# A change to a kernel

A Trainium2 kernel in raw Bass. Each change is traced through the code before it is run; then its result is given, and at the end why.

## The inputs

From the reference program:

~~~python
kernel_name = 'mk_gnn_resnorm_d4_gnn_r8_e02cb1'
~~~

The reference program's inputs, by name, type and shape:

~~~text
x: float32 [6250, 128]
src: int32 [206250]
dst: int32 [206250]
edge_attr_10: float32 [206250, 10]
edge_attr_32: float32 [206250, 32]
edge_attr_4: float32 [206250, 4]
edge_attr_64: float32 [206250, 64]
edge_weight: float32 [206250]
node_vec1: float32 [6250, 1]
L0_gnn_W: float32 [128, 128]
L0_gnn_a: float32 [256, 1]
L1_gnn_agg_W: float32 [128, 128]
L1_gnn_agg_b: float32 [128]
L1_gnn_W: float32 [256, 128]
L1_gnn_b: float32 [128]
L1_gnn_gamma: float32 [128]
L1_gnn_beta: float32 [128]
L2_gnn_W_fc1: float32 [10, 100]
L2_gnn_W_fc2: float32 [100, 128]
L2_gnn_W_sc0: float32 [32, 32]
L2_gnn_W_sc1: float32 [32, 32]
L2_gnn_W_l1_0: float32 [32, 32]
L2_gnn_W_l1_1: float32 [32, 32]
L2_gnn_W_l2_0: float32 [64, 32]
L2_gnn_W_l2_1: float32 [64, 32]
L2_gnn_W_alpha: float32 [64, 1]
L3_gnn_rad_w0: float32 [64, 256]
L3_gnn_rad_b0: float32 [256]
L3_gnn_rad_w1: float32 [256, 128]
L3_gnn_rad_b1: float32 [128]
L3_gnn_sph_w0: float32 [32, 256]
L3_gnn_sph_b0: float32 [256]
L3_gnn_sph_w1: float32 [256, 128]
L3_gnn_sph_b1: float32 [128]
L3_gnn_wq: float32 [128, 128]
L3_gnn_wk: float32 [128, 128]
L3_gnn_wv: float32 [128, 128]
~~~

## The kernel

This version passes the check below. Parts that the changes do not touch are left out, as marked.

~~~python
from contextlib import ExitStack
import concourse.bass as bass
import numpy as np
from concourse import mybir
f32 = mybir.dt.float32
bf16 = mybir.dt.bfloat16
i32 = mybir.dt.int32
i16 = mybir.dt.int16
ALU = mybir.AluOpType
ACT = mybir.ActivationFunctionType
AX = mybir.AxisListType
P = 128
# ... lines 13 to 15 left out
NW = -(-N // P)
NP = NW * P
PAD = NP - 1
T = 4
GE = T * P
S = 4
NI = -(-E // (S * GE))
NG = NI * S
# ... lines 24 to 26 left out
R = 7
# ... lines 28 to 30 left out
HID = 256
# ... lines 32 to 35 left out
class Steps:
    def __init__(self, eng, sem, base=0):
        self.eng, self.sem, self.base, self.n = eng, sem, base, 0
    def mark(self, ins):
        self.n += 1
        ins.then_inc(self.sem, 1)
    def wait(self):
        self.eng.wait_ge(self.sem, self.base + self.n)
    def do(self, ins):
        self.mark(ins)
        self.wait()
def over(ap, shape, axis):
    return ap.unsqueeze(axis).to_broadcast(shape)
def win(ap, w):
    return ap[:, bass.ds(w, 1), :].rearrange("p a f -> p (a f)")
def node_products(nc, c, name, ident, sources, weights, width, evacuate, bias=None):
    ns = len(sources)
    with ExitStack() as st:
        staged = st.enter_context(nc.sbuf_tensor(f"{name}_staged", [P, R, ns, P], f32))
        turned = st.enter_context(nc.sbuf_tensor(f"{name}_turned", [P, R, ns, P], f32))
        bank = st.enter_context(nc.psum_tensor(f"{name}_bank", [P, R, 4 * P], f32))
# ... lines 57 to 59 left out
        with nc.Block() as block:
            @block.vector
            def _(dve):
                with dve.Fori(0, NB) as i:
                    for j in range(R):
                        dve.wait_ge(turn_done, used + R * i + j + 1)
                        for n, source in enumerate(sources):
                            ins = nc.vector.tensor_copy(staged[:, j, n, :], source(R * i + j))
                        ins.then_inc(stage_done, 1)
            @block.tensor
            def _(pe):
# ... lines 71 to 74 left out
                with pe.Fori(0, NB) as i:
                    for j in range(R):
                        pe.wait_ge(stage_done, used + R * i + j + 1)
                        pe.wait_ge(out_done, used + R * i + j + 1)
                        for n in range(ns):
                            ins = nc.tensor.transpose(bank[:, j, n * P:(n + 1) * P], staged[:, j, n, :], ident)
                        ins.then_inc(turn_done, 1)
                    for j in range(R):
                        pe.wait_ge(copy_done, used + R + R * i + j + 1)
                        out = bank[:, j, 2 * P:2 * P + width]
                        for n in range(ns):
                            ins = nc.tensor.matmul(out, turned[:, j, n, :], weights[n], start=n == 0,
                                                   stop=bias is None and n == ns - 1)
                        if bias is not None:
                            ins = nc.tensor.matmul(out, bias[0], bias[1], start=False, stop=True)
                        ins.then_inc(product_done, 1)
            @block.scalar
            def _(act):
                if used == 0:
                    act.sem_inc(copy_done, R)
                if used == 0:
                    act.sem_inc(out_done, R)
# ... lines 97 to 104 left out
def layer_norm(nc, c, x, tmp, stat):
# ... lines 106 to 109 left out
    with nc.Block() as block:
        @block.vector
        def _(dve):
# ... lines 113 to 118 left out
            nc.vector.tensor_scalar(stat[:, 1], stat[:, 1], 1.0 / D, LN_EPS, ALU.mult, ALU.add).then_inc(var_ready, 1)
# ... lines 120 to 123 left out
        def _(act):
            act.wait_ge(var_ready, used + 1)
            nc.scalar.activation(stat[:, 0], stat[:, 1], ACT.Sqrt).then_inc(std_ready, 1)
def store(nc, c, pairs):
# ... lines 128 to 130 left out
        def _(sp):
            for dst, src in pairs:
                sp.dma_start(dst, src).then_inc(c.landed, 16)
            sp.wait_ge(c.landed, 16 * c.stores)
# ... lines 135 to 146 stand in the diff
def window_of(nc, first, j):
    return nc.s_assert_within(first + j, 0, NW - 1, skip_runtime_bounds_check_because="spans hold windows of real nodes")
class Sums:
    def __init__(self, nc, st, name, iota, keys, spans, acc, width, weight=None):
        self.iota, self.keys, self.spans, self.acc, self.weight = iota, keys, spans, acc, weight
        sem = nc.alloc_semaphore
        self.hot = st.enter_context(nc.sbuf_tensor(f"{name}_hot", [P, 2, T, P], f32))
        self.hot_x = st.enter_context(nc.sbuf_tensor(f"{name}_hot_x", [P, T, P], f32))
        part = st.enter_context(nc.psum_tensor(f"{name}_part", [P, 3, 512], f32))
        self.part, self.part_x = part[:, 0:2, 0:width], part[:, 2, 0:width]
# ... lines 157 to 159 left out
        self.added = sem(f"{name}_added")
        self.equal_done_x = sem(f"{name}_equal_done_x")
        self.hot_done_x = sem(f"{name}_hot_done_x")
        self.sums_done_x = sem(f"{name}_sums_done_x")
        self.added_x = sem(f"{name}_added_x")
def one_hot(nc, dve, c, hot, g, w, equal_done, count, hot_done):
    key = over(c.keys[:, bass.ds(g * T, T)], [P, T, P], 2)
    nodes = c.iota[:, bass.ds(w * P, P)].unsqueeze(1).to_broadcast([P, T, P])
    if c.weight is None:
        nc.vector.tensor_tensor(hot, nodes, key, ALU.is_equal).then_inc(hot_done, 1)
    else:
        nc.vector.tensor_tensor(hot, nodes, key, ALU.is_equal).then_inc(equal_done, 1)
        dve.wait_ge(equal_done, count)
        weight = over(c.weight[:, bass.ds(g * T, T)], [P, T, P], 2)
        nc.vector.tensor_tensor(hot, hot, weight, ALU.mult).then_inc(hot_done, 1)
def vector_hot(nc, dve, c, body, s, g):
    w = window_of(nc, body.first(s), 0)
    dve.wait_ge(c.sums_done, g + 1)
    one_hot(nc, dve, c, c.hot[:, s % 2], g, w, c.equal_done, g + 1, c.hot_done)
def vector_add(nc, dve, c, body, s, g):
    w = window_of(nc, body.first(s), 0)
# ... lines 181 to 214 stand in the diff
def tensor_sums_start(pe, c):
    pe.sem_inc(c.sums_done, 2)
    pe.sem_inc(c.sums_done_x, 1)
class EdgeMlp:
    NC = HID // P
    def __init__(self, nc, st, a, w_dram):
        def sb(name, shape, dt=f32):
            return st.enter_context(nc.sbuf_tensor(f"mlp_{name}", shape, dt))
        sem = nc.alloc_semaphore
        self.a, self.w_dram, NC = a, w_dram, self.NC
# ... lines 225 to 233 left out
        self.loaded = sem("mlp_loaded")
        self.feats_in = sem("mlp_feats_in")
        self.hid_sum = sem("mlp_hid_sum")
        self.hid_done = sem("mlp_hid_done")
# ... lines 238 to 244 stand in the diff
                 (self.b1[:, 0, :], a["rad_b1"].partition_broadcast(P)),
                 (self.b1[:, 1, :], a["sph_b1"].partition_broadcast(P))]
        with nc.Block() as block:
            @block.sync
            def _(sp):
                for to, of in loads:
# ... lines 251 to 257 stand in the diff
                pe.sem_inc(self.w_sum, 1)
            @block.scalar
            def _(act):
                act.sem_inc(self.hid_done, 2)
            @block.vector
            def _(dve):
                dve.wait_ge(self.loaded, 16 * len(loads))
                dve.sem_inc(self.w_taken, 1)
                nc.vector.tensor_tensor(self.b1[:, 0], self.b1[:, 0], self.b1[:, 1], ALU.add)
    def psum(self, nc, st, name):
        bank = st.enter_context(nc.psum_tensor(f"{name}_mlp", [P, 3, GE], f32))
        self.hid_ps, self.w_ps = bank[:, 0:2], bank[:, 2]
    def load(self, sp, u):
        sp.dma_start(self.rad[:], self.a["rad"][:, bass.ds(u * GE, GE)]).then_inc(self.feats_in, 16)
        sp.dma_start(self.sph[:], self.a["sph"][:, bass.ds(u * GE, GE)]).then_inc(self.feats_in, 16)
    def sync(self, sp, u):
        sp.wait_ge(self.hid_sum, 1 + 2 * self.NC * (u + 1))
# ... lines 275 to 282 stand in the diff
            pe.wait_ge(self.hid_done, 2 * self.NC * u + n + 1)
            w, of = (self.rad_w0, self.rad) if n < self.NC else (self.sph_w0, self.sph)
            m = n % self.NC
            nc.tensor.matmul(self.hid_ps[:, n % 2], w[:, m * P:(m + 1) * P], of[:], start=True, stop=True).then_inc(self.hid_sum, 1)
    def tensor_second(self, nc, pe, u, tiles):
        if 0 in tiles:
            pe.wait_ge(self.hid_done, 2 + 2 * self.NC * (u + 1))
            pe.wait_ge(self.w_taken, u + 1)
        for t in tiles:
            for n in range(2 * self.NC):
                ins = nc.tensor.matmul(self.w_ps[:, t * D:(t + 1) * D], self.hid[:, n, t * P:(t + 1) * P], self.w1[:, n, :],
                                       start=n == 0, stop=n == 2 * self.NC - 1)
        if T - 1 in tiles:
            ins.then_inc(self.w_sum, 1)
    def scalar(self, nc, act, u, chunks):
        if 0 in chunks:
            act.wait_ge(self.w_sum, u + 1)
        for n in chunks:
            act.wait_ge(self.hid_sum, 1 + 2 * self.NC * u + n + 1)
# ... lines 302 to 308 stand in the diff
    with ExitStack() as st:
        def sb(n, shape, dt=f32):
            return st.enter_context(nc.sbuf_tensor(f"{name}_{n}", shape, dt))
        sem = nc.alloc_semaphore
        c = Sums(nc, st, name, iota, keys, spans, acc, D + 1, weight)
        mlp.psum(nc, st, name)
        rows = sb("rows", [P, S, T, D + 1])
# ... lines 316 to 319 left out
        turn = sem(f"{name}_turn")
        gathered = [sem(f"{name}_gathered{s}") for s in range(S)]
        with nc.Block() as block:
            @block.sync
# ... lines 324 to 329 stand in the diff
                    for s in range(S):
                        if s in (0, 1):
                            mlp.scalar(nc, act, unit + i, range(2 * s, 2 * s + 2))
                        if not last:
# ... lines 334 to 341 left out
            def _(pool):
                with pool.Fori(0, NI) as i:
                    for s in range(S):
                        pool.wait_ge(staged, S * i + s + 1)
                        pool.wait_ge(rows_used, S * i + s + 1)
                        pool.sem_inc(turn, 1)
                        for t in range(T):
                            pool.indirect_dma_start(
                                rows[:, s, t, 0:D], None, table,
                                bass.IndirectOffsetOnAxis(ap=stage[:, s, t:t + 1], axis=0)).then_inc(gathered[s], 16)
            @block.vector
            def _(dve):
                nc.vector.memset(rows[:, :, :, D:D + 1], 1.0).then_inc(ones_set, 1)
                dve.sem_inc(rows_used, S)
                vector_sums_start(dve, c)
                def take(body, s, g):
                    vector_add(nc, dve, c, body, s, g)
                    dve.sem_inc(rows_used, 1)
# ... lines 360 to 390 left out
def gnn_kernel(nc, a, out):
    top = ExitStack()
    def dram(name, shape, dt=f32):
        return nc.dram_tensor(name, shape, dt).ap()
    def sb(st, name, shape, dt=f32):
        return st.enter_context(nc.sbuf_tensor(name, shape, dt))
    sem = nc.alloc_semaphore
    shared = Names()
    shared.ring = [sem(n) for n in ("stage_done", "turn_done", "copy_done", "product_done", "out_done")]
    shared.norm = [sem(n) for n in ("var_ready", "std_ready")]
    shared.landed = sem("landed")
    shared.own = Steps(nc.vector, sem("vector_steps_done"))
    shared.ring_uses = shared.norm_uses = shared.stores = 0
# ... lines 404 to 410 left out
    with top:
        iota = sb(top, "iota", [P, NP])
        own_lane = sb(top, "own_lane", [P, 1])
        ident = sb(top, "ident", [P, P])
        x = sb(top, "x", [P, NW, D])
        src = sb(top, "src", [P, NT], i32)
        spans = []
# ... lines 418 to 423 stand in the diff
        keys = sb(top, "keys", [P, NT])
        mlp_scope = ExitStack()
        mlp = EdgeMlp(nc, mlp_scope, a, w_dram)
        L0 = ExitStack()
        before = sb(L0, "before", [P, P])
        ones = sb(L0, "ones", [P, P])
        s_nodes = sb(L0, "s_nodes", [P, NW, 2])
# ... lines 431 to 441 left out
            def _(sp):
                loads = [(x[:], a["x"]), (src[:], a["src_tiles"]),
                         (dst[:], a["dst_tiles"]), (w0[:], a["L0_W"]), (a0[:], a["L0_a"]),
                         (w_ext[:, 0:D], a["L0_WT"])]
                for to, of in loads:
                    sp.dma_start(to, of).then_inc(loaded, 16)
                sp.wait_ge(loaded, 16 * len(loads))
            @block.gpsimd
            def _(pool):
                nc.gpsimd.iota(iota[:], pattern=[[1, NP]], base=0, channel_multiplier=0,
                               allow_small_or_imprecise_dtypes=True).then_inc(pool_steps, 1)
                nc.gpsimd.iota(own_lane[:], pattern=[[0, 1]], base=0, channel_multiplier=1,
                               allow_small_or_imprecise_dtypes=True).then_inc(pool_steps, 1)
            @block.vector
            def _(dve):
                dve.wait_ge(pool_steps, 2)
                nc.vector.tensor_scalar(ident[:], iota[:, 0:P], own_lane[:], None, ALU.is_equal)
                nc.vector.tensor_scalar(before[:], iota[:, 0:P], own_lane[:], None, ALU.is_gt)
                nc.vector.memset(ones[:], 1.0)
        with ExitStack() as st:
# ... lines 462 to 467 left out
            with nc.Block() as block:
                @block.sync
                def _(sp):
                    with sp.Fori(0, NB) as i:
                        for j in range(R):
                            sp.wait_ge(wh_product, R * i + j + 1)
                            sp.dma_start(xt[:, j, :], a["xT"][:, bass.ds((R * i + j) * P, P)]).then_inc(xt_loaded[j], 16)
# ... lines 475 to 493 left out
                def _(dve):
                    dve.wait_ge(ext_ready, 1)
                    nc.vector.tensor_copy(w_ext[:, D:D + 2], ps[:, R, 0:2]).then_inc(ext_done, 1)
        rec = sb(L0, "rec", [P, NT, 3], i32)
        hi = sb(L0, "hi", [P, 2, NT])
        with ExitStack() as st:
# ... lines 500 to 505 left out
            count = sb(st, "count", [P, NW])
# ... lines 507 to 518 left out
            with nc.Block() as block:
# ... lines 520 to 528 left out
                def _(pool):
                    last = s_nodes[:, NW - 1, 1:2]
                    nc.gpsimd.affine_select(out=last, in_=last, compare_op=ALU.is_gt, fill=-1e30,
                                            base=N - (NW - 1) * P, pattern=[[0, 1]], channel_multiplier=-1)
                @block.tensor
                def _(pe):
                    pe.wait_ge(counted, 1)
                    nc.tensor.matmul(count_ps[:, 0, 0:NW], before[:], count[:], start=True, stop=True)
                    nc.tensor.matmul(count_ps[:, 1, 0:NW], ones[:], count[:], start=True, stop=True).then_inc(totals_done, 1)
                @block.vector
                def _(dve):
# ... lines 540 to 549 left out
                    dve.sem_inc(first_done, 1)
                    with dve.Fori(0, NW) as w:
                        dve.wait_ge(first_done, 1 + 2 * w)
                        nc.vector.tensor_scalar(mask[:], hi[:, 0, :], iota[:, bass.ds(w, 1)], None, ALU.is_equal).then_inc(first_done, 1)
                        dve.wait_ge(first_done, 1 + 2 * w + 1)
                        nc.vector.tensor_reduce(count[:, bass.ds(w, 1)], mask[:], AX.X, ALU.add).then_inc(first_done, 1)
                    dve.wait_ge(first_done, 1 + 2 * NW)
                    dve.sem_inc(counted, 1)
# ... lines 558 to 564 left out
                    dve.sem_inc(second_done, 1)
                    with dve.Fori(0, NW) as w:
                        dve.wait_ge(second_done, 1 + 3 * w)
                        nc.vector.tensor_scalar(mask[:], hi[:, 0, :], iota[:, bass.ds(w, 1)], None, ALU.is_equal).then_inc(second_done, 1)
                        dve.wait_ge(second_done, 1 + 3 * w + 1)
                        nc.vector.tensor_tensor_scan(running[:], ones_row[:], mask[:], offset[:, bass.ds(w, 1)], ALU.mult, ALU.add).then_inc(second_done, 1)
                        dve.wait_ge(second_done, 1 + 3 * w + 2)
                        dve.sem_inc(rank_turn, 1)
# ... lines 573 to 577 left out
                    own.mark(nc.vector.tensor_scalar(group4, spot, 9, 2, ALU.logical_shift_right, ALU.logical_shift_left))
                    own.do(nc.vector.tensor_scalar(tile, spot, T - 1, None, ALU.bitwise_and))
                    own.mark(nc.vector.tensor_tensor(group4, group4, tile, ALU.bitwise_or))
                    own.do(nc.vector.tensor_scalar(spot, spot, 2, P - 1, ALU.logical_shift_right, ALU.bitwise_and))
                    own.do(nc.vector.tensor_scalar(place[:], spot, float(NT), None, ALU.mult))
# ... lines 583 to 590 stand in the diff
            mlp.psum(nc, st, "score")
            pool_sent = sem("pool_sent")
            lanes_in = [sem(f"lanes_in{s}") for s in range(S)]
            hot_ready = sem("hot_ready")
            tables_done = sem("tables_done")
            scored = sem("scored")
            rec_staged = sem("rec_staged")
            pick_own = sem("pick_own")
# ... lines 599 to 604 stand in the diff
                        rows = lo_dram[:, bass.ds(g * GE, GE)].partition_broadcast(P)
                        sp.dma_start(lanes[:, s], rows).then_inc(lanes_in[s], 16)
                    for s in range(S):
                        load(s, s)
                    with sp.Fori(0, NI - 1) as i:
# ... lines 610 to 619 stand in the diff
                    with pe.Fori(0, NI) as i:
                        for s in range(S):
                            pe.wait_ge(hot_ready, S * i + s + 1)
                            pe.wait_ge(scored, S * i + s + 1)
# ... lines 624 to 663 stand in the diff
                    with act.Fori(0, NI) as i:
# ... lines 665 to 672 stand in the diff
                    def send(s, g, i, landed):
                        pool.wait_ge(rec_staged, g + 1)
                        pool.wait_ge(scored, S + g + 1)
                        pool.sem_inc(turn, 1)
# ... lines 677 to 682 left out
                        pool.sem_inc(pool_sent, 1)
# ... lines 684 to 690 left out
                    pool.sem_inc(turn, 1)
# ... lines 692 to 696 left out
        with ExitStack() as st:
            wide = sb(st, "wide", [P, 2, NT])
            wide_i = sb(st, "wide_i", [P, NT], i32)
            ends = sb(st, "ends", [P, 2, 2, NG])
            ends_all = sb(st, "ends_all", [P, 2, 2, NG])
# ... lines 702 to 707 stand in the diff
            recs_in = sem("recs_in")
            ends_ready = sem("ends_ready")
            ends_reduced = sem("ends_reduced")
            weights_in = sem("weights_in")
            with nc.Block() as block:
                @block.sync
                def _(sp):
                    sp.dma_start(srec[:].rearrange("p g t c -> p (g t c)"),
                                 sorted_dram.rearrange("(p e) c -> p (e c)", p=P)).then_inc(recs_in, 16)
                @block.vector
                def _(dve):
# ... lines 719 to 732 left out
                    dve.sem_inc(ends_ready, 1)
# ... lines 734 to 738 left out
                    nc.vector.tensor_scalar(weight[:], weight[:], top_score[:, 2:3], None, ALU.subtract).then_inc(weights_in, 1)
                    for n in range(2):
                        lows, highs = ends_all[0:1, n, 0], ends_all[0:1, n, 1]
                        own.mark(nc.vector.tensor_scalar(row[:, n, 0], lows, -1.0, None, ALU.mult))
                        own.do(nc.vector.tensor_tensor(row[:, n, 1], highs, lows, ALU.add))
                        own.do(nc.vector.tensor_tensor_scan(row[:, n, 2], one_row[:], row[:, n, 1], 0.0, ALU.mult, ALU.add))
                        own.do(nc.vector.tensor_tensor(row[:, n, 2], row[:, n, 2], row[:, n, 1], ALU.subtract))
                        firsts = row[:, n, 0].rearrange("a (i s) -> a i s", s=S)
                        own.do(nc.vector.tensor_copy(some[:, 0], firsts[:, :, 0]))
# ... lines 748 to 764 stand in the diff
                @block.gpsimd
                def _(pool):
                    pool.wait_ge(ends_ready, 1)
                    from_all = bass.bass_isa.ReduceOp.max
                    nc.gpsimd.partition_all_reduce(top_score[:, 1:2], top_score[:, 0:1], P, from_all).then_inc(ends_reduced, 1)
                    nc.gpsimd.partition_all_reduce(ends_all[:].rearrange("p a b g -> p (a b g)"),
                                                   ends[:].rearrange("p a b g -> p (a b g)"), P, from_all).then_inc(ends_reduced, 1)
                @block.scalar
                def _(act):
                    act.wait_ge(weights_in, 1)
                    nc.scalar.activation(weight[:], weight[:], ACT.Exp)
        acc_scope = ExitStack()
        acc = sb(acc_scope, "acc0", [P, NW, D + 1])
# ... lines 778 to 780 left out
            def _(dve):
                nc.vector.memset(acc[:], 0.0)
# ... lines 783 to 805 left out
                def _(act):
                    act.wait_ge(low_ready, 1)
                    nc.scalar.activation(tmp[:], tmp[:], ACT.Exp).then_inc(exp_done, 1)
# ... lines 809 to 812 left out
        with ExitStack() as st:
# ... lines 814 to 823 left out
            with nc.psum_tensor("w_ps", [P, 2, 512], f32) as w_ps, nc.Block() as block:
# ... lines 825 to 833 left out
                def _(pe):
                    pe.wait_ge(loaded1, 16 * 7)
                    nc.tensor.matmul(w_ps[:, 0, 0:D], w_agg[:], w_bot[:], start=True, stop=True)
                    nc.tensor.matmul(w_ps[0:1, 1, 0:D], b_agg[:], w_bot[:], start=True, stop=True).then_inc(both_done, 1)
# ... lines 838 to 853 left out
                def _(dve):
                    own = shared.own
                    shape = [P, NW, D]
                    own.do(nc.vector.tensor_tensor(tmp[:], tmp[:], gamma[:, 0, :].unsqueeze(1).to_broadcast(shape), ALU.mult))
                    own.do(nc.vector.tensor_tensor(tmp[:], tmp[:], gamma[:, 1, :].unsqueeze(1).to_broadcast(shape), ALU.add))
                    nc.vector.tensor_tensor(x[:], x[:], tmp[:], ALU.add)
# ... lines 860 to 864 left out
        acc = sb(acc_scope, "acc2", [P, NW, 2 * D])
# ... lines 866 to 873 left out
                def _(sp):
                    sp.dma_start(w_y[:], a["L2_in"]).then_inc(loaded2, 16)
                    sp.dma_start(node_scale[:, 0], a["node_vec"]).then_inc(loaded2, 16)
                    sp.wait_ge(loaded2, 32)
                @block.vector
                def _(dve):
                    own = shared.own
                    dve.wait_ge(loaded2, 32)
                    own.do(nc.vector.tensor_scalar(node_scale[:, 1], node_scale[:, 0], (2 * MUL) ** -0.5, None, ALU.mult))
                    nc.vector.tensor_scalar(node_scale[:, 0], node_scale[:, 0], MUL ** -0.5, None, ALU.mult)
                    nc.vector.memset(acc[:], 0.0)
# ... lines 885 to 896 left out
                def _(sp):
                    sp.dma_start(w_z[:], a["L2_out"].rearrange("(k p) f -> p k f", p=P)).then_inc(loaded3, 16)
                    sp.wait_ge(loaded3, 16)
                @block.vector
                def _(dve):
                    nc.vector.tensor_tensor(acc[:], acc[:], over(degree[:], [P, NW, 2 * D], 2), ALU.mult)
# ... lines 903 to 908 left out
                def _(dve):
                    own = shared.own
                    shape = [P, NW, D]
                    own.do(nc.vector.tensor_tensor(x[:], x[:], direct[:], ALU.add))
                    own.do(nc.vector.tensor_tensor(direct[:], conv[:, :, 0:D], conv[:, :, D:D + 1].to_broadcast(shape), ALU.mult))
                    nc.vector.tensor_tensor(x[:], x[:], direct[:], ALU.add)
# ... lines 915 to 917 left out
        acc = sb(acc_scope, "acc3", [P, NW, D])
# ... lines 919 to 924 left out
                def _(sp):
                    sp.dma_start(w_qkv[:], a["L3_wqkv"]).then_inc(loaded4, 16)
                    sp.wait_ge(loaded4, 16)
# ... lines 928 to 945 left out
            def _(dve):
                nc.vector.tensor_tensor(x[:], x[:], acc[:], ALU.add)
# ... lines 948 to 952 left out
def conv_edges(nc, shared, a, iota, spans, keys, src, y_dram, acc):
    with ExitStack() as st:
        sem = nc.alloc_semaphore
        def sb(name, shape, dt=f32):
            return st.enter_context(nc.sbuf_tensor(f"conv_{name}", shape, dt))
        c = Sums(nc, st, "conv", iota, keys, spans, acc, 2 * D)
        rows = sb("rows", [P, S, T, D])
# ... lines 960 to 970 left out
        w_ps = st.enter_context(nc.psum_tensor("conv_w_ps", [P, 2, T, D], f32))
# ... lines 972 to 984 left out
            def _(sp):
                for to, of in [(w1[:], a["L2_fc1"]), (w2[:], a["L2_fc2"]), (harm[:], a["harm"])]:
                    sp.dma_start(to, of).then_inc(loaded, 16)
                sp.wait_ge(loaded, 48)
            @block.vector
            def _(dve):
                own = shared.own
                dve.wait_ge(loaded, 48)
                own.do(nc.vector.tensor_scalar(w2[:], w2[:], 0.1, None, ALU.mult))
                nc.vector.tensor_scalar(w2[:, MUL:2 * MUL], w2[:, MUL:2 * MUL], 3 ** -0.5, None, ALU.mult)
        with nc.Block() as block:
# ... lines 996 to 1038 left out
            def _(pe):
                def first(n, slot, count):
                    pe.wait_ge(scalars_in[slot], count)
                    nc.tensor.matmul(hid_ps[0:100, n], w1[:], scalars[:, slot, :], start=True, stop=True).then_inc(hid_sum, 1)
                def second(g, n):
                    pe.wait_ge(hid_done, g + 1)
                    for t in range(T):
                        ins = nc.tensor.matmul(w_ps[:, n, t, :], hid[:, n, t * P:(t + 1) * P], w2[:], start=True, stop=True)
# ... lines 1047 to 1101 left out
def attention_edges(nc, shared, a, iota, own_lane, spans, keys, src, lo_dram, w_dram, q_parts, kv_dram, acc):
    with ExitStack() as st:
        sem = nc.alloc_semaphore
        def sb(name, shape, dt=f32):
            return st.enter_context(nc.sbuf_tensor(f"att_{name}", shape, dt))
# ... lines 1107 to 1110 left out
        lanes = sb("lanes", [P, S, GE], bf16)
        hot_t = sb("hot_t", [P, 2, GE], bf16)
# ... lines 1113 to 1119 left out
        q_ps = st.enter_context(nc.psum_tensor("att_q_ps", [P, 3, T, D], f32))
# ... lines 1121 to 1128 left out
        q_done_x = sem("att_q_done_x")
        q_taken_x = sem("att_q_taken_x")
# ... lines 1131 to 1133 left out
        lanes_in = [sem(f"att_lanes_in{s}") for s in range(S)]
        with nc.Block() as block:
            @block.sync
            def _(sp):
                sp.dma_start(cut[:], a["cut"]).then_inc(loaded, 16)
# ... lines 1139 to 1146 left out
        with nc.Block() as block:
            @block.sync
            def _(sp):
                def load_lanes(s, g):
                    sp.dma_start(lanes[:, s], lo_dram[1, bass.ds(g * GE, GE)].partition_broadcast(P)).then_inc(lanes_in[s], 16)
                def load_w(s, g):
                    sp.wait_ge(rows_used, g + 1)
                    sp.dma_start(w_rows[:, s].rearrange("p t f -> p (t f)"),
                                 w_dram[:, bass.ds(g * T * D, T * D)]).then_inc(w_in[s], 16)
# ... lines 1156 to 1165 left out
            def _(act):
                def indices(s, g):
                    nc.scalar.copy(stage[:, s], src[:, bass.ds(g * T, T)]).then_inc(staged, 1)
# ... lines 1169 to 1175 left out
            def _(pool):
                with pool.Fori(0, NI) as i:
                    for s in range(S):
                        pool.wait_ge(staged, S * i + s + 1)
                        pool.wait_ge(rows_used, S * i + s + 1)
                        pool.sem_inc(turn, 1)
                        for t in range(T):
                            pool.indirect_dma_start(
                                kv_rows[:, s, t, :], None, kv_dram,
                                bass.IndirectOffsetOnAxis(ap=stage[:, s, t:t + 1], axis=0)).then_inc(gathered[s], 16)
            @block.tensor
            def _(pe):
                def pick_q(s, slot, w):
                    for t in range(T):
                        for n in range(3):
                            ins = nc.tensor.matmul(q_ps[:, slot, t, :], hot_t[:, s % 2, t * P:(t + 1) * P],
# ... lines 1192 to 1197 left out
                def one_body(i, first):
                    body = Body(pe, spans, i)
                    for s in range(S):
                        g = S * i + s
# ... lines 1202 to 1213 stand in the diff
                tensor_sums_start(pe, c)
                one_body(0, True)
                with pe.Fori(1, NI) as i:
                    one_body(i, False)
                sums(Body(pe, spans, NI - 1), S - 1, NG - 1)
            @block.vector
            def _(dve):
                def columns(slot, s, count, g):
                    dve.wait_ge(lanes_in[slot], count)
                    dve.wait_ge(q_done, g)
                    nc.vector.tensor_scalar(hot_t[:, s], lanes[:, slot], own_lane[:], None, ALU.is_equal).then_inc(hot_t_done, 1)
                def q_of_window(s, g, w, k):
# ... lines 1226 to 1230 left out
                    dve.wait_ge(q_done_x, k + 1)
# ... lines 1232 to 1234 left out
                    dve.sem_inc(q_taken_x, 1)
                    own.do(nc.vector.tensor_tensor(q, q, qk[:], ALU.add))
                def one_body(i, first, last):
                    own = Steps(dve, own_done, i * (4 * S))
                    body = Body(dve, spans, i)
                    for s in range(S):
# ... lines 1241 to 1251 stand in the diff
                        dve.wait_ge(w_in[s], 16 * (i + 1))
                        own.do(nc.vector.tensor_tensor(qk[:], qk[:], w_rows[:, s], ALU.mult))
                        own.do(nc.vector.tensor_reduce(alpha[:], qk[:].rearrange("p t (h d) -> p t h d", h=HEADS), AX.X, ALU.add))
                        own.do(nc.vector.tensor_tensor(alpha[:], alpha[:], over(cut[:, bass.ds(g * T, T)], [P, T, HEADS], 2), ALU.mult))
                        v = kv_rows[:, s, :, D:].rearrange("p t (h d) -> p t h d", h=HEADS)
                        nc.vector.tensor_tensor(msgs[:, s % 2].rearrange("p t (h d) -> p t h d", h=HEADS), v,
                                                over(alpha[:], [P, T, HEADS, HD], 3), ALU.mult).then_inc(msg_done, 1)
                        vector_hot(nc, dve, c, body, s, g)
                        dve.wait_ge(msg_done, 2 + g + 1)
                        dve.sem_inc(rows_used, 1)
                        if s > 0 or not first:
                            vector_add(nc, dve, c, body, s - 1, g - 1)
                dve.sem_inc(rows_used, S)
                dve.sem_inc(msg_done, 2)
                dve.sem_inc(q_taken_x, 1)
                vector_sums_start(dve, c)
                dve.wait_ge(lanes_in[0], 16)
                nc.vector.tensor_scalar(hot_t[:, 0], lanes[:, 0], own_lane[:], None, ALU.is_equal).then_inc(hot_t_done, 1)
# ... lines 1270 to 1335 left out
~~~

## The check

Each version is built for the chip and then run in the instruction-level simulator with its race detector on. The run must end, and the outputs must be finite and agree with the reference within bounds. A version can fail by a data race, a semaphore race, a deadlock, NaN or inf, wrong values, a read of memory that it has not written, or a refusal by the build. The simulator fills memory that was never written with NaN and refuses most reads of bytes that still belong to an earlier tile.

## Change 1, to the kernel above

~~~diff
--- before.py
+++ after.py
@@ -135,12 +135,14 @@
 class Body:
     def __init__(self, eng, spans, i):
         self.word = eng.value_load(spans.bodies[:, bass.ds(i, 1)], min_val=0, max_val=2 ** 31 - 1)
-        self.any_more = eng.snap(self.word >> (6 * (S + 1)))
+        self.mores = eng.value_load(spans.mores[:, bass.ds(i, 1)], min_val=0, max_val=2 ** (S + 1) - 1)
         self.firsts, self.eng = {}, eng
     def first(self, s):
         if s not in self.firsts:
             self.firsts[s] = self.eng.snap((self.word >> (6 * (s + 1))) & 63)
         return self.firsts[s]
+    def more(self, s):
+        return self.eng.snap((self.mores >> (s + 1)) & 1)
 def load_more(eng, spans, g):
     v = eng.value_load(spans.groups[:, bass.ds(g, 1)], min_val=0, max_val=2 ** 31 - 1)
     return eng.snap(v & 63), eng.snap(v >> 6)
@@ -181,34 +183,32 @@
     dve.wait_ge(c.sums_done, 2 + g + 1)
     dve.wait_ge(c.added, 2 + g)
     nc.vector.tensor_tensor(win(c.acc, w), win(c.acc, w), c.part[:, s % 2], ALU.add).then_inc(c.added, 1)
-    with dve.If(body.any_more > 0):
+    with dve.If(body.more(s) > 0):
         more, before = load_more(dve, c.spans, g)
-        with dve.If(more > 0):
-            with dve.Fori(0, more) as j:
-                w = window_of(nc, body.first(s), 1 + j)
-                k = dve.snap(before + j)
-                dve.wait_ge(c.sums_done_x, k + 1)
-                one_hot(nc, dve, c, c.hot_x[:], g, w, c.equal_done_x, k + 1, c.hot_done_x)
-                dve.wait_ge(c.sums_done_x, 1 + k + 1)
-                dve.wait_ge(c.added, 2 + g + 1)
-                nc.vector.tensor_tensor(win(c.acc, w), win(c.acc, w), c.part_x, ALU.add).then_inc(c.added_x, 1)
-                dve.wait_ge(c.added_x, 1 + k + 1)
+        with dve.Fori(0, more) as j:
+            w = window_of(nc, body.first(s), 1 + j)
+            k = dve.snap(before + j)
+            dve.wait_ge(c.sums_done_x, k + 1)
+            one_hot(nc, dve, c, c.hot_x[:], g, w, c.equal_done_x, k + 1, c.hot_done_x)
+            dve.wait_ge(c.sums_done_x, 1 + k + 1)
+            dve.wait_ge(c.added, 2 + g + 1)
+            nc.vector.tensor_tensor(win(c.acc, w), win(c.acc, w), c.part_x, ALU.add).then_inc(c.added_x, 1)
+            dve.wait_ge(c.added_x, 1 + k + 1)
 def tensor_sums(nc, pe, c, body, s, g, rows):
     pe.wait_ge(c.hot_done, g + 1)
     pe.wait_ge(c.added, g + 1)
     for t in range(T):
         ins = nc.tensor.matmul(c.part[:, s % 2], c.hot[:, s % 2, t, :], rows[:, t, :], start=t == 0, stop=t == T - 1)
     ins.then_inc(c.sums_done, 1)
-    with pe.If(body.any_more > 0):
+    with pe.If(body.more(s) > 0):
         more, before = load_more(pe, c.spans, g)
-        with pe.If(more > 0):
-            with pe.Fori(0, more) as j:
-                k = pe.snap(before + j)
-                pe.wait_ge(c.hot_done_x, k + 1)
-                pe.wait_ge(c.added_x, k + 1)
-                for t in range(T):
-                    ins = nc.tensor.matmul(c.part_x, c.hot_x[:, t, :], rows[:, t, :], start=t == 0, stop=t == T - 1)
-                ins.then_inc(c.sums_done_x, 1)
+        with pe.Fori(0, more) as j:
+            k = pe.snap(before + j)
+            pe.wait_ge(c.hot_done_x, k + 1)
+            pe.wait_ge(c.added_x, k + 1)
+            for t in range(T):
+                ins = nc.tensor.matmul(c.part_x, c.hot_x[:, t, :], rows[:, t, :], start=t == 0, stop=t == T - 1)
+            ins.then_inc(c.sums_done_x, 1)
 def vector_sums_start(dve, c):
     dve.sem_inc(c.added, 2)
     dve.sem_inc(c.added_x, 1)
@@ -238,7 +238,6 @@
         self.w_sum = sem("mlp_w_sum")
         self.w_taken = sem("mlp_w_taken")
         self.w_stored = sem("mlp_w_stored")
-        self.w_free = sem("mlp_w_free")
         loads = [(self.rad_w0[:], a["rad_w0"]), (self.sph_w0[:], a["sph_w0"]), (self.b0[:], a["b0"]),
                  (self.w1[:, 0:NC], a["rad_w1"].rearrange("(k p) f -> p k f", p=P)),
                  (self.w1[:, NC:], a["sph_w1"].rearrange("(k p) f -> p k f", p=P)),
@@ -251,7 +250,7 @@
                     sp.dma_start(to, of).then_inc(self.loaded, 16)
                 self.load(sp, 0)
                 sp.wait_ge(self.loaded, 16 * len(loads))
-                sp.sem_inc(self.w_free, 1)
+                sp.sem_inc(self.w_stored, 16)
             @block.tensor
             def _(pe):
                 pe.sem_inc(self.hid_sum, 1)
@@ -275,8 +274,8 @@
         self.load(sp, u + 1)
         sp.wait_ge(self.w_taken, 1 + u + 1)
         sp.dma_start(self.w_dram[:, bass.ds(u * T * D, T * D)], self.w[:].rearrange("p t f -> p (t f)")).then_inc(self.w_stored, 16)
-        sp.wait_ge(self.w_stored, 16 * (u + 1))
-        sp.sem_inc(self.w_free, 1)
+    def stored(self, sp, u):
+        sp.wait_ge(self.w_stored, 16 * (u + 2))
     def tensor_first(self, nc, pe, u, chunks):
         pe.wait_ge(self.feats_in, 32 * (u + 1))
         for n in chunks:
@@ -302,7 +301,7 @@
             nc.scalar.activation(self.hid[:, n], self.hid_ps[:, n % 2], ACT.Silu, bias=self.b0[:, n:n + 1]).then_inc(self.hid_done, 1)
     def vector(self, nc, dve, u):
         dve.wait_ge(self.w_sum, 1 + u + 1)
-        dve.wait_ge(self.w_free, u + 1)
+        dve.wait_ge(self.w_stored, 16 * (u + 1))
         nc.vector.tensor_tensor(self.w[:], self.w_ps.rearrange("p (t f) -> p t f", t=T),
                                 self.b1[:, 0].unsqueeze(1).to_broadcast([P, T, D]), ALU.add).then_inc(self.w_taken, 1)
 def sum_rows(nc, name, iota, keys, spans, table, indices, acc, mlp, unit, weight=None):
@@ -324,6 +323,7 @@
             def _(sp):
                 with sp.Fori(0, NI) as i:
                     mlp.sync(sp, unit + i)
+                mlp.stored(sp, unit + NI - 1)
             @block.scalar
             def _(act):
                 def body(i, last):
@@ -418,6 +418,7 @@
         for n in range(2):
             spans.append(Names())
             spans[n].bodies = sb(top, f"bodies{n}", [1, NI], i32)[:]
+            spans[n].mores = sb(top, f"mores{n}", [1, NI], i32)[:]
             spans[n].groups = sb(top, f"groups{n}", [1, NG], i32)[:]
         stat = sb(top, "stat", [P, 2, NW])
         degree = sb(top, "degree", [P, NW])
@@ -583,8 +584,9 @@
                     nc.vector.tensor_tensor(spot, place[:], group4, ALU.add)
         with ExitStack() as st:
             lanes = sb(st, "lanes", [P, S, 2, GE], bf16)
-            hot_t = sb(st, "hot_t", [P, S, 2, GE])
-            pick = sb(st, "pick", [P, 2, T, 2, NW])
+            hot_t = sb(st, "hot_t", [P, S, 2, GE], bf16)
+            s_parts = sb(st, "s_parts", [P, 3, 2, NW], bf16)
+            pick = sb(st, "pick", [P, T, 2, NW])
             pick_prod = sb(st, "pick_prod", [P, T, 2, NW])
             stage = sb(st, "rec_stage", [P, S, T, 4], i32)
             score_ps = st.enter_context(nc.psum_tensor("score_ps", [P, S, 512], f32))
@@ -599,6 +601,15 @@
             turn = sem("scatter_turn")
             sent = [sem(f"sent{s}") for s in range(S)]
             with nc.Block() as block:
+                @block.vector
+                def _(dve):
+                    own = shared.own
+                    scores = s_nodes[:].rearrange("p w k -> p k w")
+                    for n in range(3):
+                        own.do(nc.vector.tensor_copy(s_parts[:, n], scores))
+                        if n < 2:
+                            own.do(nc.vector.tensor_tensor(scores, scores, s_parts[:, n], ALU.subtract))
+            with nc.Block() as block:
                 @block.sync
                 def _(sp):
                     def load(s, g):
@@ -610,10 +621,11 @@
                         for s in range(S):
                             sp.wait_ge(hot_ready, S * i + s + 1)
                             load(s, S * (i + 1) + s)
-                        mlp.sync(sp, 2 * i)
-                        mlp.sync(sp, 2 * i + 1)
+                            if s % 2 == 1:
+                                mlp.sync(sp, 2 * i + s // 2)
                     mlp.sync(sp, 2 * NI - 2)
                     mlp.sync(sp, 2 * NI - 1)
+                    mlp.stored(sp, 2 * NI - 1)
                 @block.tensor
                 def _(pe):
                     pe.sem_inc(tables_done, S)
@@ -624,40 +636,46 @@
                             table = score_ps[:, s, 0:T * 2 * NW].rearrange("p (t k w) -> p t k w", t=T, k=2)
                             for t in range(T):
                                 for n in range(2):
-                                    ins = nc.tensor.matmul(table[:, t, n, :], hot_t[:, s, n, t * P:(t + 1) * P],
-                                                           s_nodes[:, :, n], start=True, stop=True)
+                                    for m in range(3):
+                                        ins = nc.tensor.matmul(table[:, t, n, :], hot_t[:, s, n, t * P:(t + 1) * P],
+                                                               s_parts[:, m, n, :], start=m == 0, stop=m == 2)
                             ins.then_inc(tables_done, 1)
-                            if s == 1:
-                                mlp.tensor_first(nc, pe, 2 * i, range(4))
-                        mlp.tensor_second(nc, pe, 2 * i, range(T))
-                        mlp.tensor_first(nc, pe, 2 * i + 1, range(4))
-                        mlp.tensor_second(nc, pe, 2 * i + 1, range(T))
+                            if s % 2 == 0:
+                                mlp.tensor_first(nc, pe, 2 * i + s // 2, range(2 * mlp.NC))
+                            else:
+                                mlp.tensor_second(nc, pe, 2 * i + s // 2, range(T))
                 @block.vector
                 def _(dve):
                     dve.sem_inc(scored, S)
-                    def body(i, first):
-                        for s in range(S):
-                            dve.wait_ge(lanes_in[s], 16 * (i + 1))
-                            dve.wait_ge(tables_done, S * i + s + 1)
-                            nc.vector.tensor_scalar(hot_t[:, s], lanes[:, s], own_lane[:], None, ALU.is_equal).then_inc(hot_ready, 1)
+                    def columns(s, g, count):
+                        dve.wait_ge(lanes_in[s], count)
+                        dve.wait_ge(tables_done, g + 1)
+                        nc.vector.tensor_scalar(hot_t[:, s], lanes[:, s], own_lane[:], None, ALU.is_equal).then_inc(hot_ready, 1)
+                    def body(i, first, last):
                         own = Steps(dve, pick_own, i * (2 * S))
                         for s in range(S):
                             g = S * i + s
                             windows = hi[:, :, bass.ds(g * T, T)].rearrange("p k t -> p t k").unsqueeze(3).to_broadcast([P, T, 2, NW])
                             cols = iota[:, 0:NW].unsqueeze(1).unsqueeze(1).to_broadcast([P, T, 2, NW])
-                            own.do(nc.vector.tensor_tensor(pick[:, 0], cols, windows, ALU.is_equal))
+                            own.do(nc.vector.tensor_tensor(pick[:], cols, windows, ALU.is_equal))
                             dve.wait_ge(tables_done, S + g + 1)
                             table = score_ps[:, s, 0:T * 2 * NW].rearrange("p (t k w) -> p t k w", t=T, k=2)
-                            own.do(nc.vector.tensor_tensor(pick_prod[:], pick[:, 0], table, ALU.mult))
+                            own.do(nc.vector.tensor_tensor(pick_prod[:], pick[:], table, ALU.mult))
                             dve.wait_ge(pool_sent, g + 1)
                             score = stage[:, s, :, 3].bitcast(f32)
                             nc.vector.tensor_reduce(score, pick_prod[:], AX.XY, ALU.add).then_inc(scored, 1)
-                            if s == 0 and not first:
+                            if not last:
+                                columns(s, S * (i + 1) + s, 16 * (i + 2))
+                            if s == 2:
+                                mlp.vector(nc, dve, 2 * i)
+                            elif s == 0 and not first:
                                 mlp.vector(nc, dve, 2 * i - 1)
-                        mlp.vector(nc, dve, 2 * i)
-                    body(0, True)
-                    with dve.Fori(1, NI) as i:
-                        body(i, False)
+                    for s in range(S):
+                        columns(s, s, 16)
+                    body(0, True, False)
+                    with dve.Fori(1, NI - 1) as i:
+                        body(i, False, False)
+                    body(NI - 1, False, True)
                     mlp.vector(nc, dve, 2 * NI - 1)
                 @block.scalar
                 def _(act):
@@ -665,8 +683,8 @@
                         for s in range(S):
                             act.wait_ge(pool_sent, S * i + s + 1)
                             nc.scalar.copy(stage[:, s, :, 0:3], rec[:, bass.ds((S * i + s) * T, T), :]).then_inc(rec_staged, 1)
-                            if s % 2 == 1:
-                                mlp.scalar(nc, act, 2 * i + s // 2, range(4))
+                            if s % 2 == 0:
+                                mlp.scalar(nc, act, 2 * i + s // 2, range(2 * mlp.NC))
                 @block.gpsimd
                 def _(pool):
                     pool.sem_inc(pool_sent, S - 2)
@@ -702,6 +720,7 @@
             row = sb(st, "row", [1, 2, 3, NG])
             row_i = sb(st, "row_i", [1, 2, 3, NG], i32)
             one_row = sb(st, "one_row", [1, NG])
+            any_more = sb(st, "any_more", [1, NG])
             some = sb(st, "some", [1, 3, NI])
             some_i = sb(st, "some_i", [1, 3, NI], i32)
             top_score = sb(st, "top_score", [P, 3])
@@ -748,17 +767,18 @@
                         for m in range(1, S):
                             own.do(nc.vector.tensor_scalar(some[:, 1], firsts[:, :, m], float(64 ** m), None, ALU.mult))
                             own.do(nc.vector.tensor_tensor(some[:, 0], some[:, 0], some[:, 1], ALU.add))
-                        mores = row[:, n, 1].rearrange("a (i s) -> a i s", s=S)
-                        own.do(nc.vector.tensor_reduce(some[:, 1], mores, AX.X, ALU.max))
-                        own.do(nc.vector.tensor_tensor(some[:, 1, 1:], some[:, 1, 1:], mores[:, 0:NI - 1, S - 1], ALU.max))
-                        own.do(nc.vector.tensor_scalar(some[:, 1], some[:, 1], 1.0, None, ALU.min))
-                        own.mark(nc.vector.memset(some[:, 2, 0:1], 0.0))
-                        own.do(nc.vector.tensor_copy(some[:, 2, 1:], firsts[:, 0:NI - 1, S - 1]))
-                        own.do(nc.vector.tensor_copy(some_i[:], some[:]))
-                        own.mark(nc.vector.tensor_scalar(some_i[:, 1], some_i[:, 1], 6 * (S + 1), None, ALU.logical_shift_left))
+                        own.mark(nc.vector.memset(some[:, 1:3, 0:1], 0.0))
+                        own.do(nc.vector.tensor_copy(some[:, 1, 1:], firsts[:, 0:NI - 1, S - 1]))
+                        own.do(nc.vector.tensor_copy(some_i[:, 0:2], some[:, 0:2]))
                         own.do(nc.vector.tensor_scalar(some_i[:, 0], some_i[:, 0], 6, None, ALU.logical_shift_left))
-                        own.do(nc.vector.tensor_tensor(some_i[:, 0], some_i[:, 0], some_i[:, 1], ALU.bitwise_or))
-                        own.mark(nc.vector.tensor_tensor(spans[n].bodies, some_i[:, 0], some_i[:, 2], ALU.bitwise_or))
+                        own.do(nc.vector.tensor_tensor(spans[n].bodies, some_i[:, 0], some_i[:, 1], ALU.bitwise_or))
+                        own.do(nc.vector.tensor_scalar(any_more[:], row[:, n, 1], 1.0, None, ALU.min))
+                        mores = any_more[:].rearrange("a (i s) -> a i s", s=S)
+                        own.do(nc.vector.tensor_copy(some[:, 2, 1:], mores[:, 0:NI - 1, S - 1]))
+                        for m in range(S):
+                            own.do(nc.vector.tensor_scalar(some[:, 1], mores[:, :, m], float(2 ** (m + 1)), None, ALU.mult))
+                            own.do(nc.vector.tensor_tensor(some[:, 2], some[:, 2], some[:, 1], ALU.add))
+                        own.mark(nc.vector.tensor_copy(spans[n].mores, some[:, 2]))
                         own.do(nc.vector.tensor_copy(row_i[:, n], row[:, n]))
                         own.do(nc.vector.tensor_scalar(row_i[:, n, 2], row_i[:, n, 2], 6, None, ALU.logical_shift_left))
                         own.do(nc.vector.tensor_tensor(spans[n].groups, row_i[:, n, 1], row_i[:, n, 2], ALU.bitwise_or))
@@ -1202,12 +1222,11 @@
                         pe.wait_ge(hot_t_done, g + 1)
                         pe.wait_ge(msg_done, g + 1)
                         pick_q(s, s % 2, window_of(nc, body.first(s), 0)).then_inc(q_done, 1)
-                        with pe.If(body.any_more > 0):
+                        with pe.If(body.more(s) > 0):
                             more, before = load_more(pe, spans, g)
-                            with pe.If(more > 0):
-                                with pe.Fori(0, more) as j:
-                                    pe.wait_ge(q_taken_x, before + j + 1)
-                                    pick_q(s, 2, window_of(nc, body.first(s), 1 + j)).then_inc(q_done_x, 1)
+                            with pe.Fori(0, more) as j:
+                                pe.wait_ge(q_taken_x, before + j + 1)
+                                pick_q(s, 2, window_of(nc, body.first(s), 1 + j)).then_inc(q_done_x, 1)
                         if s > 0 or not first:
                             sums(body, s - 1, g - 1)
                 pe.sem_inc(q_done, 1)
@@ -1241,11 +1260,10 @@
                         g = S * i + s
                         if s < S - 1 or not last:
                             columns((s + 1) % S, (s + 1) % 2, 16 * (i + 1 + (s == S - 1)), g + 1)
-                        with dve.If(body.any_more > 0):
+                        with dve.If(body.more(s) > 0):
                             more, before = load_more(dve, spans, g)
-                            with dve.If(more > 0):
-                                with dve.Fori(0, more) as j:
-                                    q_of_window(s, g, window_of(nc, body.first(s), 1 + j), dve.snap(before + j))
+                            with dve.Fori(0, more) as j:
+                                q_of_window(s, g, window_of(nc, body.first(s), 1 + j), dve.snap(before + j))
                         dve.wait_ge(q_done, 1 + g + 1)
                         dve.wait_ge(gathered[s], 16 * T * (i + 1))
                         own.do(nc.vector.tensor_tensor(qk[:], q_ps[:, s % 2], kv_rows[:, s, :, 0:D], ALU.mult))
~~~

### Trace

1. Hunks in order.
 - `Body`: `any_more` becomes a second word `mores`, loaded from `spans.mores`, with `more(s)` = bit s+1.
 - `vector_add`, `tensor_sums`: guard is `body.more(s)`, and the inner `If(more > 0)` is gone.
 - `EdgeMlp`: `w_free` removed, `w_stored` seeded with 16, new `stored`, and `vector` waits on `w_stored`.
 - `sum_rows`: `mlp.stored` after the SP loop.
 - `spans[n].mores`: [1, NI] i32.
 - Score scope: `hot_t` in bf16, `s_parts` [P, 3, 2, NW] bf16, `pick` loses a dimension, and a new Vector block splits the scores.
 - Score SP: `mlp.sync` moves inside the `s` loop.
 - Score PE: three matmuls per `table[:, t, n, :]`, with first/second MLP parts alternating by `s`.
 - Score DVE: `columns` for the next trip is interleaved, and `mlp.vector(2i)` moves to s == 2.
 - Score ACT: MLP at even `s`.
 - Spans build: `any_more`, `some`, `spans.mores`.
 - Attention: guards as in `tensor_sums`.

2. `mores` bits. `some[:, 2, 1:]` takes the previous body's group S-1 as bit 0, and `memset(some[:, 1:3, 0:1], 0.0)` fills column 0 of rows 1 and 2. The loop adds `2 ** (m + 1)` times the clipped flag, so group m sits at bit m+1, and the maximum is 2+4+8+16+1 = 31 = 2^5-1. `more(-1)` shifts by 0 and `more(3)` shifts by 4. This agrees with `first(s)`, which uses 6*(s+1). The last call, `Body(pe, spans, NI - 1)` with S-1, reads bit 4 of that body. The bits are right.

3. Does an inner loop now run with zero trips? The flag is min(row[:, n, 1], 1) and `groups` carries `row_i[:, n, 1]` in its low 6 bits. A set bit therefore means more >= 1. Vector and Tensor read the same flag for the same group. Closed by `tensor_scalar(any_more[:], row[:, n, 1], 1.0, None, ALU.min)`.

4. `some` hazards: `own.mark(memset)` is followed by an `own.do` copy whose wait counts both. `some_i[:, 0:2]` copies rows 0 and 1 after both are written. Row 1 is reused as scratch only after that copy has been waited on. `spans.mores` is written under a mark, covered by the next `do`. Ordered.

5. `w_stored` values. Seed 16. `vector(0)` waits for 16. Store 0 is issued after `w_taken >= 2` and brings it to 32. `vector(1)` waits for 32, so store 0 has landed before `w` is rewritten. Store 1 needs `w_taken >= 3`, which comes after `vector(1)`. Can two stores share the count in flight, the hazard the Trainium skill's DMA page describes for one semaphore? No: store u is issued only after `vector(u)`, which waited for store u-1 in full. `stored(u)` waits for 16*(u+2) = seed plus u+1 stores. Correct.

6. New score split block. `s_parts[:, n]` is bf16, and the in-place `subtract` leaves an fp32 remainder. Each step uses `own.do`. Three bf16 pieces cover about 24 bits. `start=m == 0, stop=m == 2` opens and closes each column group before the next begins, on one PE queue. Both matmul operands are bf16 in SBUF and the one-hot values 0 and 1 are exact. `hot_t` shrinks from 16 KiB to 8 KiB per partition, so space falls.

7. Score DVE, start. `columns(s, s, 16)` for s = 0..3 waits `lanes_in[s] >= 16`, met by SP's four initial loads, and `tables_done >= s + 1`, met by PE's `sem_inc(tables_done, S)` = 4. `hot_ready` becomes 4. PE at i=0, s=0 builds table 0 (`scored >= 1`, seeded with 4), giving `tables_done` = 5.

8. Body 0, s=0 on DVE: pick, wait `tables_done >= 5`, multiply, reduce, then `columns(0, 4, 32)`. This needs `lanes_in[0] >= 32`, which SP's trip i=0, s=0 supplies: `hot_ready >= 1` holds and `load(0, 4)` is issued. It proceeds. `hot_t[:, 0]` is rewritten only after `tables_done >= 5`, when table 0's matmuls are complete.

9. Body 0, s=1: `columns(1, 5, 32)` needs `lanes_in[1] >= 32`. SP at s=1 passes `hot_ready >= 2` and issues `load(1, 5)`. It proceeds. SP then enters `mlp.sync(sp, 0)`, as s % 2 == 1 and 2*0 + 0 = 0.

10. What does `sync(0)` wait for? First `hid_sum >= 1 + 2*NC` = 5. PE gives this in `tensor_first(0)` at s=0, with Scalar draining the chunks at its own s=0 (`pool_sent` is seeded with S-2 = 2). It is met, and features for unit 1 are loaded. Then `sp.wait_ge(self.w_taken, 1 + u + 1)` with u=0: `w_taken >= 2`. The seed is 1, and the only other increment is in `mlp.vector`.

11. Where is `mlp.vector(0)` on Vector? In body 0 under `if s == 2`, printed after `if not last: columns(s, S * (i + 1) + s, 16 * (i + 2))`. At s=2, i=0, that call is `columns(2, 6, 32)`, whose first line is `dve.wait_ge(lanes_in[2], 32)`.

12. Who raises `lanes_in[2]` to 32? The initial `load(2, 2)` gives 16. The next is `load(2, 6)` in SP's i=0, s=2, which stands behind `mlp.sync(sp, 0)` in SP's own stream. Could the load come from elsewhere? `load` is called only in those two places on SP, and each call adds 16.

13. The cycle: SP in `sync(0)` waits for `w_taken` 2; Vector at s=2 waits for `lanes_in[2]` 32 before it can run `mlp.vector(0)`; that load is after `sync(0)`. `mlp.vector(-1)` is not run at s=0 because `first` is true. No timing breaks this, since both are blocking waits in program order. Body 0 is called with last=False, so `columns` is definitely present.

14. Does it need a particular NI? SP's `Fori(0, NI - 1)` and Vector's `Fori(1, NI - 1)` presuppose several bodies, and the first already stops. In the earlier order all four lane loads of a trip came before either `sync`, which the new order gives up.

15. Remaining places. Attention guards match on both engines, with `hot_t` and the `q_done_x` counts unchanged. PE's `tensor_second(0)` at s=1 waits for `hid_done` 2+4 and `w_taken >= 1`, both reachable, so `w_sum` arrives. Only `vector(0)` is missing.

16. Weighing: the bit masks, the `w_stored` seed and the bf16 split all hold. The score block stops in its first body on every schedule, before any span word is used. The forecast is a deadlock between SP's `sync(0)` and Vector's `columns(2, 6, 32)`.

Verdict before the run: it deadlocks (chance of passing: 3 in 100).

### Result

The version deadlocked.

~~~text
DeadlockException: Deadlock detected!
simulate(): machine quiescent with 40 timeline(s) still parked — deadlock:
  Core 0: SP waits for DVE, DVE waits for SP.
  The program has branches, so an instruction said to be still to come may never run.
  Core 0: SP is stuck at I-11870 (FusedRegOps, just before kernel.py:276): mlp_w_taken (Sem114) is 1 and must be >= 2. DVE I-936 (TensorTensor, kernel.py
~~~

## Trying a fix

Step 13 found it: SP's `mlp_w_taken` is 1 and must be 2; the DVE part of the message is cut. The columns-first order also blocks `mlp.vector(2 * i - 1)` at s == 0, behind `sync(2 * i - 1)`. With SP's order kept, both calls must precede `columns`.

~~~diff
--- before.py
+++ after.py
@@ -665,10 +665,10 @@
                             score = stage[:, s, :, 3].bitcast(f32)
                             nc.vector.tensor_reduce(score, pick_prod[:], AX.XY, ALU.add).then_inc(scored, 1)
-                            if not last:
-                                columns(s, S * (i + 1) + s, 16 * (i + 2))
                             if s == 2:
                                 mlp.vector(nc, dve, 2 * i)
                             elif s == 0 and not first:
                                 mlp.vector(nc, dve, 2 * i - 1)
+                            if not last:
+                                columns(s, S * (i + 1) + s, 16 * (i + 2))
                     for s in range(S):
                         columns(s, s, 16)
~~~

`mlp.vector(2 * i)` needs `tensor_second` from PE's s == 1, whose one-hots came from the previous body, and the preceding store, so nothing it waits for needs the next `columns`. The same holds for `2 * i - 1` at s == 0. SP then leaves each sync and issues the next lane load. Counts and space stay unchanged. The remaining risk is a fault that the early stop hid, in the bf16 split or the span masks. Chance of passing: 88 in 100.

The patched version passed the check.

The pass confirms that moving both `mlp.vector` calls ahead of `columns` cures the deadlock; it tests neither half alone, and the patched version was not run on a chip. "Came from the previous body" fails for body 0, whose one-hots come from `columns(s, s, 16)`. Given up: at s == 2, and at s == 0 from body 1 on, the next one-hot is formed only after `mlp.vector`, and so after Vector's waits for `w_sum` and `w_stored`.

## Why change 1 failed

The rule comes from the code: blocking waits in each engine's program order must not form a cycle, within a trip or across its edge. Before the change SP issued a trip's four lane loads ahead of both syncs, and Vector waited for no lane load of a later trip before the `mlp.vector` that a sync needed. A chip would hang too.

The trace in hindsight. The forecast was right, by the true cause; steps 10 to 13 decided it. The message confirms SP's value and the pair SP and DVE. Left untraced was the later cycle through `sync(1)`: it needs `vector(1)`, behind `columns(0, 8, 48)`, whose load is in SP's trip 1; no run shows it. Step 14 names the lost order of loads, but restoring that order alone would not have sufficed. The patched version leaves the masks of step 2, the `w_stored` seed of step 5 and the bf16 split of step 6 as they were, so the check accepts them there.

To carry over. When one engine starts prefetching for the next trip inside its body and the loading engine's waits are interleaved, list both streams in program order and check that no load the consumer awaits stands behind a wait on something the consumer does only afterwards, across the trip boundary too.
